# A change to a kernel

A Trainium2 kernel in raw Bass. Each change is traced through the code before it is run; then its result is given, and at the end why.

## The inputs

From the reference program:

~~~python
kernel_name = 'mk_gnn_preln_d1_gnn_r8_2a8192'
~~~

The reference program's inputs, by name, type and shape:

~~~text
x: float32 [12500, 256]
src: int32 [200000]
dst: int32 [200000]
edge_attr_32: float32 [200000, 32]
L0_gnn_W0: float32 [256, 256]
L0_gnn_a_src0: float32 [4, 64]
L0_gnn_a_dst0: float32 [4, 64]
L0_gnn_b0: float32 [256]
L0_gnn_W1: float32 [256, 256]
L0_gnn_a_src1: float32 [4, 64]
L0_gnn_a_dst1: float32 [4, 64]
L0_gnn_b1: float32 [256]
~~~

## The kernel

This version passes the check below. Parts that the changes do not touch are left out, as marked.

~~~python
from contextlib import ExitStack
import concourse.bass as bass
from concourse import mybir
ALU = mybir.AluOpType
ACT = mybir.ActivationFunctionType
AX = mybir.AxisListType
F32 = mybir.dt.float32
BF16 = mybir.dt.bfloat16
I32 = mybir.dt.int32
I16 = mybir.dt.int16
P = 128
BIG = 1.0e30
def wide(ap, axis, n):
    shape = list(ap.shape)
    return ap.unsqueeze(axis).broadcast_to(shape[:axis] + [n] + shape[axis:])
def two_layer_graph_attention(nc, x, src, dst, edge_attr, W0, a_src0, a_dst0, b0, W1, a_src1, a_dst1, b1, out):
    N, D = x.shape
    E = src.shape[0]
    H, C = a_src0.shape
    HC = H * C
    HW = C + 2
    ROW = H * HW
    KC = D // P
    SLOTS = 14
    CH = SLOTS * P
    CHUNKS = -(-E // CH)
    FULL = E // CH
    TAIL = E - FULL * CH
    NB = 4
    STEPS = -(-(CHUNKS + N // P) // (2 * NB)) * (2 * NB)
    HALF_STEPS = STEPS // 2
    NPAD = N + P
    CAP = 20000.0
    LEAST = 1.0e-30
    PARTS = [(0, 4), (4, 7), (7, 10), (10, SLOTS)]
    DVE_PARTS = 3
    assert CHUNKS == FULL + 1 and CHUNKS % NB == 0 and CHUNKS < P and D == HC and KC == 2 and N < CAP
    GROUP = 4
    GROUPS = N // (GROUP * P)
    REST = N - GROUPS * GROUP * P
    XB = 4
    TURNS = GROUPS // XB
    assert GROUPS % XB == 0 and P < REST <= 2 * P
    with ExitStack() as ctx:
        def sb(name, shape, dt=F32):
            return ctx.enter_context(nc.sbuf_tensor(name, shape, dt))
        def sem(name):
            return ctx.enter_context(nc.semaphore(name))
        def dram(name, shape, dt):
            return nc.dram_tensor(name, shape, dt, kind="Internal").ap()
        table = [dram("table0", [NPAD, ROW], F32), dram("table1", [NPAD, ROW], F32)]
        E_DST, E_FIRST, E_LAST, E_TURN, E_SRC = range(5)
        edges = dram("edges", [CHUNKS + 1, P, 5 * SLOTS], F32)
        dst_row = dram("dst_row", [CHUNKS + 1, CH], I16)
        M_A, M_B, M_X, M_Y = range(4)
        marks = dram("marks", [CHUNKS + 1, 4 * P], F32)
        act_pad = dram("act_pad", [NPAD, D], F32)
        bank = [ctx.enter_context(nc.psum_tensor(f"bank{i}", [P, 512], F32)) for i in range(8)]
        rows_all = sb("rows_all", [P, NB, SLOTS, ROW])
        G = [rows_all[:, u] for u in range(NB)]
        G4 = [g.rearrange("p t (h c) -> p t h c", h=H) for g in G]
        CR = CHUNKS + 1
        spare = rows_all[0:CR].rearrange("p u t c -> p (u t c)")
        edges_c = spare[:, 0:5 * CH].rearrange("c (p f t) -> c p f t", f=5, t=SLOTS)
        dst_c = spare[:, 5 * CH:6 * CH].bitcast(I32)
        src_c = spare[:, 6 * CH:7 * CH].bitcast(I32)
        cap_c = spare[:, 7 * CH:8 * CH]
        ident = sb("ident", [P, P])
        ones = sb("ones", [P, P])
        iota_i = sb("iota_i", [P, P], I32)
        iota_f = sb("iota_f", [P, P])
        node_i = sb("node_i", [P, 1], I32)
        node_f = sb("node_f", [P, 1])
# ... lines 74 to 100 left out
        F_BASE, F_HEIR, F_CHUNK, F_CLAMP = range(4)
        field = sb("field", [HALF_STEPS, 4, 2])
        steps = sb("steps", [P, 4, 2 * STEPS])
        T_CHUNK, T_BASE, T_CLAMP = range(3)
# ... lines 105 to 122 left out
        dloc = sb("dloc", [P, SLOTS])
        node = sb("node", [P, 1])
        onehot = [sb(f"onehot{k}", [P, SLOTS, P]) for k in range(2)]
# ... lines 126 to 128 left out
        PITCH = SLOTS + 1
# ... lines 130 to 134 left out
        RP = P + 3
        runs = sb("runs", [H, 2 * RP])
        carry = sb("carry", [H, 2, P])
# ... lines 138 to 142 left out
        logit = sb("logit", [P, 2, H, SLOTS])
        fall = sb("fall", [P, H, SLOTS])
        weight_1 = sb("weight_1", [P, H])
        weight_r = sb("weight_r", [P, H])
# ... lines 147 to 170 left out
        tail_y = sb("tail_y", [P, D])
        pad_ready, const_ready, cast_ready = sem("pad_ready"), sem("const_ready"), sem("cast_ready")
        w_landed, a_landed, bias_landed = sem("w_landed"), sem("a_landed"), sem("bias_landed")
        dst_landed, src_landed, base_landed = sem("dst_landed"), sem("src_landed"), sem("base_landed")
        base_ready, bases_done = sem("base_ready"), sem("bases_done")
        edges_ready, edges_stored = sem("edges_ready"), sem("edges_stored")
        wT_done, wT_copied, wa_done, w_ext_ready = sem("wT_done"), sem("wT_copied"), sem("wa_done"), sem("w_ext_ready")
        prep_step, edge_step = sem("prep_step"), sem("edge_step")
        steps_ready, fields_ready, fields_done = sem("steps_ready"), sem("fields_ready"), sem("fields_done")
        gathers_begun, aggr_begun, loads_begun = sem("gathers_begun"), sem("aggr_begun"), sem("loads_begun")
        stores_begun, carries_begun = sem("stores_begun"), sem("carries_begun")
        zero_stored = sem("zero_stored")
        tail_landed, tail_ready, tail_stored = sem("tail_landed"), sem("tail_ready"), sem("tail_stored")
        x_landed = [sem(f"x_landed{b}") for b in range(XB)]
        stats_done = [sem(f"stats_done{b}") for b in range(2)]
        mv_done = [sem(f"mv_done{b}") for b in range(2)]
        sdev_done = [sem(f"sdev_done{b}") for b in range(2)]
        rstd_done = [sem(f"rstd_done{b}") for b in range(2)]
        shift_done = [sem(f"shift_done{b}") for b in range(2)]
        normed = [sem(f"normed{b}") for b in range(2)]
        hnT_done = [sem(f"hnT_done{b}") for b in range(2)]
        hnT_copied = [sem(f"hnT_copied{b}") for b in range(2)]
        rows_done = [sem(f"rows_done{b}") for b in range(2)]
        rows_copied = [sem(f"rows_copied{b}") for b in range(2)]
        rows_stored = [sem(f"rows_stored{b}") for b in range(2)]
        step_sems = ("dloc_ready turn_ready node_ready onehotT_ready part0_ready rest_ready part1_ready parts_ready ad_done "
                     "value_ready ahead_ready behind_ready run_ready onehot_ready rowT_done prior_ready a_ready b_ready carry_ready "
                     "carryT_done of_node_ready known_ready reach_ready reached_ready max_ready pre_ready logit_ready fall_ready "
                     "w_ready wmax_ready act_weighted sum_done weight1_ready weightr_ready mmax_ready absent_ready emax_ready total_max_ready "
                     "self_z_ready old_z_ready max_z_ready node_l_ready node_d_ready no_old_ready old_max_ready least_max_ready share_ready old_part_ready own_part_ready "
                     "total_ready weight_ready inv_ready summed_ready mean_ready heir_ready old_done "
                     "act_ready actT_done actT_copied row_done row_copied y_ready").split()
        s = {n: sem(n) for n in step_sems}
        s["weighted"] = [sem(f"weighted{k}") for k in range(DVE_PARTS)]
        for n in "edge_landed mark_landed self_landed x2_landed landed".split():
            s[n] = [sem(f"{n}{u}") for u in range(NB)]
        s["dst_landed"] = [sem(f"dst_landed{k}") for k in range(2)]
        stored, act_stored = sem("stored"), sem("act_stored")
        from_one = [normed, hnT_done, rows_done, hnT_copied, rows_copied]
        block = ctx.enter_context(nc.Block())
        def group_rows(ap, q, size):
            return ap[bass.ds(q * (GROUP * P), size * P), :].rearrange("(t p) c -> p t c", p=P)
        class Group:
            def __init__(self, i, j):
                self.i, self.j = i, j
                self.q = i * XB + j
                self.xb, self.turn = j % XB, i + j // XB
                self.b, self.n = j % 2, i * (XB // 2) + j // 2
                self.last = isinstance(self.q, int) and self.q == GROUPS
                self.sizes = LAST if self.last else WHOLE
        class Step:
            def __init__(self, eng, L, r, rounds_, u, counts):
                self.L, self.u, self.r = L, u % NB, r
                self.eng, self.counts, self.at = eng, counts, u
                self.i = r + L * (rounds_ + 1) + u // NB if L else r + u // NB
                self.k = self.i * NB + self.u
                self.half = u % 2
            def done(self, back):
                at = self.at + NB + 1 - back
                if at not in self.counts:
                    value = self.k + (NB + 1 - back)
                    self.counts[at] = value if isinstance(value, int) else self.eng.snap(value)
                return self.counts[at]
            def landed(self, each):
                return self.i * each + each
# ... lines 236 to 238 left out
                def run(r, first, counts, n=4, skip=0):
                    body(*[None if j < skip or j >= n else Step(eng, L, r, rounds_, first + j, counts) for j in range(4)])
# ... lines 241 to 250 left out
        CONSTS, ALL_CONSTS = 10, 17
        WHOLE, LAST = [P] * GROUP, [P, REST - P]
        @block.sync
        def _(sp):
# ... lines 255 to 274 left out
            def load_group(g):
                if not g.last:
                    sp.dma_start(xg[g.xb][:], group_rows(x, g.q, GROUP)).then_inc(x_landed[g.xb], 16)
                else:
                    r = GROUPS * GROUP * P
                    sp.dma_start(xg[g.xb][:, 0, :], x[r:r + P, :]).then_inc(x_landed[g.xb], 16)
                    sp.dma_start(xg[g.xb][0:g.sizes[1], 1, :], x[r + P:N, :]).then_inc(x_landed[g.xb], 16)
# ... lines 282 to 292 left out
            for L in range(2):
                with nc.sync.Fori(0, rounds_ + 1) as r:
                    counts = {}
                    for u in range(NB):
                        t = Step(sp, L, r, rounds_, u, counts)
                        chunk = sp.value_load(steps_i[0:1, T_CHUNK, bass.ds(t.k, 1)], min_val=0, max_val=CHUNKS)
                        base = sp.value_load(steps_i[0:1, T_BASE, bass.ds(t.k, 1)], min_val=0, max_val=N)
                        sp.wait_ge(s["reach_ready"], t.done(4))
                        nc.sync.sem_inc(loads_begun, 1)
                        sp.dma_start(edge[u][:].rearrange("p f t -> p (f t)"),
# ... lines 303 to 317 left out
                        else:
                            sp.wait_ge(zero_stored, 16)
                            sp.wait_ge(rows_stored[0], 16 * (GROUPS // 2 + 2))
                            sp.wait_ge(rows_stored[1], 16 * (GROUPS // 2))
# ... lines 322 to 334 left out
        def _(pool):
            step = [0]
            def link(ins):
                step[0] += 1
                ins.then_inc(const_ready, 1)
                pool.wait_ge(const_ready, step[0])
# ... lines 341 to 360 left out
            link(nc.gpsimd.memset(zero[:], 0.0))
            pool.dma_start(table[0][N:NPAD, :], zero[:]).then_inc(zero_stored, 16)
            link(nc.gpsimd.memset(turn[:], -BIG))
            link(nc.gpsimd.memset(value[:], 0.0))
# ... lines 365 to 370 left out
            def then(ins):
                done[0] += 1
                ins.then_inc(edge_step, 1)
                pool.wait_ge(edge_step, done[0])
# ... lines 375 to 400 left out
            then(nc.gpsimd.tensor_tensor(m[:, M_Y, 0:P - 1], hi[:, 0:P - 1], lo[:, 1:P], ALU.subtract))
            nc.gpsimd.tensor_scalar(m[:], m[:], BIG, 1.0, ALU.mult, ALU.mult).then_inc(edges_ready, 1)
            def store_group(g):
                pool.wait_ge(rows_copied[g.b], g.n * GROUP + len(g.sizes) + 1)
                if not g.last:
                    pool.dma_start(group_rows(table[0], g.q, GROUP), row0[g.b][:]).then_inc(rows_stored[g.b], 16)
                else:
                    r = GROUPS * GROUP * P
                    pool.dma_start(table[0][r:r + P, :], row0[g.b][:, 0, :]).then_inc(rows_stored[g.b], 16)
                    pool.dma_start(table[0][r + P:N, :], row0[g.b][0:g.sizes[1], 1, :]).then_inc(rows_stored[g.b], 16)
# ... lines 411 to 417 left out
            for L in range(2):
# ... lines 419 to 424 left out
                with nc.gpsimd.Fori(0, rounds_ + 1) as r:
                    counts = {}
                    for u in range(NB):
                        t = Step(pool, L, r, rounds_, u, counts)
                        pool.wait_ge(s["sum_done"], t.done(4))
                        pool.wait_ge(s["edge_landed"][u], t.landed(16))
                        nc.gpsimd.sem_inc(gathers_begun, 1)
# ... lines 432 to 437 left out
        def _(act):
# ... lines 439 to 449 left out
            def norm_group(g):
                m = len(g.sizes)
                act.wait_ge(mv_done[g.b], g.n + 1)
                nc.scalar.activation(sdev[g.b][:, 0:m], mv[g.b][:, 0:m, 1], ACT.Sqrt, bias=eps[:, 0:1]).then_inc(sdev_done[g.b], 1)
                act.wait_ge(shift_done[g.b], g.n + 1)
                if not isinstance(g.q, int) or g.q > 1:
                    for k in range(2):
                        act.wait_ge(hnT_done[k], g.i * (XB // 2 * GROUP) + (g.j // 2 - 1) * GROUP + (g.b + 1) * GROUP // 2 + 1)
                for t, r in enumerate(g.sizes):
                    nc.scalar.activation(hn[g.b][0:r, t, :], xg[g.xb][0:r, t, :], ACT.Relu,
                                         bias=shift[g.b][0:r, t:t + 1], scale=rstd[g.b][0:r, t:t + 1]).then_inc(normed[g.b], 1)
            def move_rows(g):
                if not isinstance(g.n, int) or g.n > 0:
                    act.wait_ge(rows_stored[g.b], g.n * 16)
                for t, r in enumerate(g.sizes):
                    act.wait_ge(rows_done[t % 2], g.n * GROUP + g.b * GROUP // 2 + t // 2 + 1 + 1)
                    nc.scalar.activation(row0[g.b][0:r, t, :], bank[3 + t][0:r, 0:ROW], ACT.Identity).then_inc(rows_copied[g.b], 1)
# ... lines 467 to 480 left out
                    norm_group(Group(i, j + 1))
                    move_rows(Group(i, j))
            for j in range(XB):
                norm_group(Group(TURNS - 1, j + 1))
                move_rows(Group(TURNS - 1, j))
            move_rows(Group(TURNS, 0))
            act.wait_ge(steps_ready, 1)
            def weigh_last(t):
                t0, t1 = PARTS[DVE_PARTS]
                act.wait_ge(s["w_ready"], t.done(0))
                for j in range(t0, t1):
                    for h in range(H):
                        last = nc.scalar.activation(G4[t.u][:, j, h, 0:C], G4[t.u][:, j, h, 0:C], ACT.Copy,
                                                    scale=G4[t.u][:, j, h, C:C + 1])
                last.then_inc(s["act_weighted"], 1)
            def move_actT(t):
                if t.L == 0:
                    act.wait_ge(s["actT_done"], t.done(0))
                    act.wait_ge(s["row_done"], t.done(1))
                    nc.scalar.activation(act_oT[:], bank[6][:, 0:KC * P].rearrange("c (k n) -> c k n", n=P),
                                         ACT.Copy).then_inc(s["actT_copied"], 1)
            def shares(t):
                act.wait_ge(s["node_d_ready"], t.done(0))
                nc.scalar.activation(share[:], node_d[:], ACT.Exp).then_inc(s["share_ready"], 1)
                act.wait_ge(s["share_ready"], t.done(0))
                act.wait_ge(s["old_done"], t.done(0))
                act.wait_ge(s["total_ready"], t.done(1))
                for h in range(H):
                    last = nc.scalar.activation(old_part[:, h, :], bank[5][:, h * HW:h * HW + C + 1], ACT.Copy, scale=share[:, 1, h:h + 1])
                last.then_inc(s["old_part_ready"], 1)
                act.wait_ge(s["summed_ready"], t.done(1))
                for h in range(H):
                    last = nc.scalar.activation(own_part[:, h, :], self_row[t.u][:, h * HW:h * HW + C], ACT.Copy, scale=share[:, 0, h:h + 1])
                last.then_inc(s["own_part_ready"], 1)
            def exponentials(t):
                act.wait_ge(s["fall_ready"], t.done(0))
                nc.scalar.activation(G4[t.u][:, :, :, C].rearrange("p t h -> p h t"), fall[:], ACT.Exp).then_inc(s["w_ready"], 1)
            def gelu(t):
                act.wait_ge(s["mean_ready"], t.done(0))
                if t.L == 0:
                    act.wait_ge(s["actT_done"], t.done(2))
                else:
                    act.wait_ge(s["y_ready"], t.r * NB + t.at + 3)
                    act.wait_ge(act_stored, t.r * (NB * 16) + t.at * 16 + 16)
                nc.scalar.activation(act_o[t.half][:], mean_o[:], ACT.Gelu).then_inc(s["act_ready"], 1)
            def store(t):
                base = act.value_load(steps_i[0:1, T_BASE, bass.ds(t.k, 1)], min_val=0, max_val=N)
                if t.L == 0:
                    act.wait_ge(s["row_done"], t.done(0))
                    act.wait_ge(stored, t.k * 16 + 16)
                    nc.scalar.activation(row1[:], bank[7][:, 0:ROW], ACT.Copy).then_inc(s["row_copied"], 1)
                    act.wait_ge(s["row_copied"], t.done(0))
                    nc.scalar.sem_inc(stores_begun, 1)
                    act.dma_start(table[1][bass.ds(base, P), :], row1[:]).then_inc(stored, 16)
                else:
# ... lines 536 to 542 left out
                    nc.scalar.sem_inc(stores_begun, 1)
                    act.dma_start(act_pad[bass.ds(base, P), :], act_o[t.half][:]).then_inc(act_stored, 16)
            def act_body(earlier, before, now, after):
                if now:
# ... lines 547 to 559 left out
        def _(dve):
            step = [0]
            def link(ins):
                step[0] += 1
                ins.then_inc(prep_step, 1)
                dve.wait_ge(prep_step, step[0])
# ... lines 566 to 581 left out
            def find_windows():
                dve.wait_ge(bases_done, 1)
                dve.wait_ge(cast_ready, 1)
                link(nc.vector.tensor_copy(bases[:], bank[5][:, 0:CR]))
                link(nc.vector.tensor_tensor(gap[:], bases[:, 1:CR], bases[:, 0:CHUNKS], ALU.subtract))
                link(nc.vector.tensor_copy(gap_i[:], gap[:]))
                link(nc.vector.tensor_scalar(gap_i[:], gap_i[:], 7, None, ALU.arith_shift_right))
                link(nc.vector.tensor_copy(windows[:], gap_i[:]))
                link(nc.vector.tensor_scalar(windows[:], windows[:], 1.0, None, ALU.add))
                link(nc.vector.tensor_tensor_scan(upto[:], windows[:], windows[:], 0.0, ALU.add, ALU.bypass))
                link(nc.vector.tensor_tensor(prior[:], upto[:], windows[:], ALU.subtract))
# ... lines 593 to 636 left out
            def stats_group(g):
                dve.wait_ge(x_landed[g.xb], g.turn * 16 + 16 * (2 if g.last else 1))
                for t, r in enumerate(g.sizes):
                    last = nc.vector.bn_stats(stats[g.b][0:r, t, :], xg[g.xb][0:r, t, :])
                last.then_inc(stats_done[g.b], 1)
                dve.wait_ge(stats_done[g.b], g.n + 1)
                nc.vector.sem_inc(aggr_begun, 1)
                for t, r in enumerate(g.sizes):
                    last = nc.vector.bn_aggr(mv[g.b][0:r, t, :], stats[g.b][0:r, t, :])
                last.then_inc(mv_done[g.b], 1)
            def scales_group(g):
                dve.wait_ge(sdev_done[g.b], g.n + 1)
                m = len(g.sizes)
                nc.vector.reciprocal(rstd[g.b][:, 0:m], sdev[g.b][:, 0:m]).then_inc(rstd_done[g.b], 1)
                dve.wait_ge(rstd_done[g.b], g.n + 1)
                nc.vector.scalar_tensor_tensor(out=shift[g.b][:, 0:m], in0=mv[g.b][:, 0:m, 0], scalar=-1.0,
                                               in1=rstd[g.b][:, 0:m], op0=ALU.mult, op1=ALU.mult).then_inc(shift_done[g.b], 1)
            def copy_tile(g, t):
                k = t % 2
                done = g.n * GROUP + g.b * GROUP // 2 + t // 2
                dve.wait_ge(rows_done[k], done + 1)
                dve.wait_ge(hnT_done[k], done + 1 + 1)
                nc.vector.tensor_copy(hnT[k][:, :, 0:g.sizes[t]],
                                      bank[1 + k][:, 0:KC * P].rearrange("c (k n) -> c k n", n=P)[:, :, 0:g.sizes[t]]
                                      ).then_inc(hnT_copied[k], 1)
            def between(g, after):
                copy_tile(g, 0)
                stats_group(after)
                copy_tile(g, 1)
                scales_group(after)
                for t in range(2, GROUP):
                    copy_tile(g, t)
            stats_group(Group(0, 0))
            scales_group(Group(0, 0))
            with nc.vector.Fori(0, TURNS - 1) as i:
                for j in range(XB):
                    between(Group(i, j), Group(i, j + 1))
            for j in range(XB):
                between(Group(TURNS - 1, j), Group(TURNS - 1, j + 1))
            for t in range(len(LAST)):
                copy_tile(Group(TURNS, 0), t)
            dve.wait_ge(bias_landed, 32)
            def logits_of(u):
                return self_row[u][:].rearrange("p (h c) -> p c h", h=H)[:, C:HW, :]
            def one_hots_of_nodes(t):
                dve.wait_ge(s["edge_landed"][t.u], t.landed(16))
                dve.wait_ge(s["onehot_ready"], t.done(1))
                nc.vector.tensor_scalar(dloc[:], edge[t.u][:, E_DST, :], steps[:, F_BASE, bass.ds(t.k, 1)], None, ALU.subtract
                                        ).then_inc(s["dloc_ready"], 1)
                dve.wait_ge(s["onehotT_ready"], t.done(1))
                nc.vector.tensor_scalar(node[:], node_f[:], steps[:, F_BASE, bass.ds(t.k, 1)], None, ALU.add).then_inc(s["node_ready"], 1)
                dve.wait_ge(s["run_ready"], t.done(1))
                nc.vector.tensor_copy(turn[:, 0:H * PITCH].rearrange("p (h t) -> p h t", t=PITCH)[:, :, 1:SLOTS],
                                      wide(edge[t.u][:, E_TURN, 1:SLOTS], 1, H)).then_inc(s["turn_ready"], 1)
                dve.wait_ge(s["carry_ready"], t.done(1))
                nc.vector.tensor_copy(runs[:, 0:1], runs[:, P:P + 1]).then_inc(s["prior_ready"], 1)
                dve.wait_ge(s["dst_landed"][t.half], (t.i * 2 + t.u // 2) * 16 + 16)
                dve.wait_ge(s["node_ready"], t.done(0))
                dve.wait_ge(s["ad_done"], t.done(2))
                nc.vector.tensor_scalar(onehotT[t.half][:].rearrange("d t e -> d (t e)"), dst_b[t.half][:], node[:, 0:1], None, ALU.is_equal
                                        ).then_inc(s["onehotT_ready"], 1)
            def logit_parts(t):
                of = logits_of(t.u)
                dve.wait_ge(s["self_landed"][t.u], t.landed(16))
                dve.wait_ge(s["ad_done"], t.done(1))
                nc.vector.tensor_copy(logit_p[:, 0], of).then_inc(s["part0_ready"], 1)
                dve.wait_ge(s["part0_ready"], t.done(0))
                nc.vector.tensor_tensor(logit_r[:], of, logit_p[:, 0], ALU.subtract).then_inc(s["rest_ready"], 1)
                dve.wait_ge(s["rest_ready"], t.done(0))
                nc.vector.tensor_copy(logit_p[:, 1], logit_r[:]).then_inc(s["part1_ready"], 1)
                dve.wait_ge(s["part1_ready"], t.done(0))
                nc.vector.tensor_tensor(logit_p[:, 2], logit_r[:], logit_p[:, 1], ALU.subtract).then_inc(s["parts_ready"], 1)
            def weigh(t, part):
                t0, t1 = PARTS[part]
                if part == 0:
                    dve.wait_ge(s["w_ready"], t.done(0))
                    nc.vector.tensor_tensor(G4[t.u][:, :, :, C + 1].rearrange("p t h -> p h t"), G4[t.u][:, :, :, C].rearrange("p t h -> p h t"),
                                            value[:, 1, :, 0:SLOTS], ALU.mult).then_inc(s["wmax_ready"], 1)
                rows = G[t.u][:, t0:t1, :].rearrange("p t (h c) -> p (t h) c", h=H)
                nc.vector.tensor_tensor(rows[:, :, 0:C], rows[:, :, 0:C], rows[:, :, C:C + 1].broadcast_to([P, (t1 - t0) * H, C]), ALU.mult
                                        ).then_inc(s["weighted"][part], 1)
            def take_values(t):
                dve.wait_ge(s["landed"][t.u], t.landed(16 * SLOTS))
                dve.wait_ge(s["pre_ready"], t.done(1))
                nc.vector.tensor_copy(value[:, 0, :, 0:SLOTS], G4[t.u][:, :, :, C].rearrange("p t h -> p h t")).then_inc(s["value_ready"], 1)
            def scan_runs(t):
                flat = value[:, 0].rearrange("p h t -> p (h t)")
                size = H * PITCH
                dve.wait_ge(s["value_ready"], t.done(0))
                dve.wait_ge(s["turn_ready"], t.done(0))
                dve.wait_ge(s["rowT_done"], t.done(1))
                nc.vector.tensor_tensor_scan(ahead[:].rearrange("p h t -> p (h t)"), turn[:, 0:size], flat, 0.0, ALU.add, ALU.max
                                             ).then_inc(s["ahead_ready"], 1)
                nc.vector.tensor_tensor_scan(behind[:].rearrange("p h t -> p (h t)")[:, ::-1], turn[:, 1:size + 1][:, ::-1], flat[:, ::-1],
                                             0.0, ALU.add, ALU.max).then_inc(s["behind_ready"], 1)
            def one_hots_of_edges(t):
                dve.wait_ge(s["dloc_ready"], t.done(0))
                dve.wait_ge(s["sum_done"], t.done(2))
                nc.vector.tensor_tensor(onehot[t.half][:], wide(iota_f[:], 1, SLOTS), wide(dloc[:], 2, P), ALU.is_equal
                                        ).then_inc(s["onehot_ready"], 1)
            def run_maxima(t):
                dve.wait_ge(s["ahead_ready"], t.done(0))
                dve.wait_ge(s["behind_ready"], t.done(0))
                dve.wait_ge(s["known_ready"], t.done(1))
                nc.vector.tensor_tensor(run_max[:], ahead[:], behind[:], ALU.max).then_inc(s["run_ready"], 1)
            def scan_partitions(t):
                dve.wait_ge(s["mark_landed"][t.u], t.landed(16))
                dve.wait_ge(s["rowT_done"], t.done(0))
                dve.wait_ge(s["prior_ready"], t.done(0))
                nc.vector.tensor_tensor_scan(runs[:, 1:P + 1], mark[t.u][:, M_A, :], bank[1][0:H, 0:P], runs[:, 0:1], ALU.add, ALU.max
                                             ).then_inc(s["a_ready"], 1)
                nc.vector.tensor_tensor_scan(runs[:, RP - 1:RP - 1 + P][:, ::-1], mark[t.u][:, M_B, ::-1], bank[1][0:H, P:2 * P][:, ::-1],
                                             -BIG, ALU.add, ALU.max).then_inc(s["b_ready"], 1)
                dve.wait_ge(s["a_ready"], t.done(0))
                dve.wait_ge(s["b_ready"], t.done(0))
                dve.wait_ge(s["carryT_done"], t.done(1))
                nc.vector.tensor_tensor(carry[:], runs[:].rearrange("h (k g) -> h k g", k=2)[:, :, 0:P], mark[t.u][:, M_X:M_Y + 1, :], ALU.add
                                        ).then_inc(s["carry_ready"], 1)
            def node_shares(t):
                S = bank[3 + t.half][:, 0:ROW].rearrange("p (h c) -> p h c", h=H)
                own = logits_of(t.u)
                old = bank[5][:, 0:ROW].rearrange("p (h c) -> p h c", h=H)
                dve.wait_ge(s["old_done"], t.done(0))
                nc.vector.tensor_scalar(no_old[:], old[:, :, C], 0.0, -BIG, ALU.is_le, ALU.mult).then_inc(s["no_old_ready"], 1)
                dve.wait_ge(s["sum_done"], t.done(0))
                nc.vector.tensor_scalar(weight_1[:], S[:, :, C], LEAST, None, ALU.max).then_inc(s["weight1_ready"], 1)
                dve.wait_ge(s["no_old_ready"], t.done(0))
                nc.vector.tensor_tensor(old_max[:], old[:, :, C + 1], no_old[:], ALU.add).then_inc(s["old_max_ready"], 1)
                dve.wait_ge(s["weight1_ready"], t.done(0))
                nc.vector.reciprocal(weight_r[:], weight_1[:]).then_inc(s["weightr_ready"], 1)
                nc.vector.tensor_scalar(absent[:], S[:, :, C], LEAST, -BIG, ALU.is_lt, ALU.mult).then_inc(s["absent_ready"], 1)
                dve.wait_ge(s["weightr_ready"], t.done(0))
                nc.vector.tensor_tensor(mean_max[:], S[:, :, C + 1], weight_r[:], ALU.mult).then_inc(s["mmax_ready"], 1)
                dve.wait_ge(s["old_max_ready"], t.done(0))
                nc.vector.tensor_tensor(least_max[:], old_max[:], own[:, 0], ALU.max).then_inc(s["least_max_ready"], 1)
                dve.wait_ge(s["mmax_ready"], t.done(0))
                dve.wait_ge(s["absent_ready"], t.done(0))
                nc.vector.tensor_tensor(edge_max[:], mean_max[:], absent[:], ALU.add).then_inc(s["emax_ready"], 1)
                dve.wait_ge(s["node_l_ready"], t.done(1))
                nc.vector.tensor_tensor(node_z[:, 0], own[:, 0], own[:, 1], ALU.add).then_inc(s["self_z_ready"], 1)
                dve.wait_ge(s["emax_ready"], t.done(0))
                dve.wait_ge(s["least_max_ready"], t.done(0))
                nc.vector.tensor_tensor(total[:, :, C + 1], edge_max[:], least_max[:], ALU.max).then_inc(s["total_max_ready"], 1)
                nc.vector.tensor_tensor(node_z[:, 1], old_max[:], own[:, 1], ALU.add).then_inc(s["old_z_ready"], 1)
                dve.wait_ge(s["total_max_ready"], t.done(0))
                nc.vector.tensor_tensor(node_z[:, 2], total[:, :, C + 1], own[:, 1], ALU.add).then_inc(s["max_z_ready"], 1)
                dve.wait_ge(s["self_z_ready"], t.done(0))
                dve.wait_ge(s["old_z_ready"], t.done(0))
                dve.wait_ge(s["max_z_ready"], t.done(0))
                dve.wait_ge(s["node_d_ready"], t.done(1))
                nc.vector.scalar_tensor_tensor(out=node_l[:], in0=node_z[:], scalar=0.2, in1=node_z[:], op0=ALU.mult, op1=ALU.max
                                               ).then_inc(s["node_l_ready"], 1)
                dve.wait_ge(s["node_l_ready"], t.done(0))
                dve.wait_ge(s["share_ready"], t.done(1))
                nc.vector.tensor_tensor(node_d[:], node_l[:, 0:2], node_l[:, 2:3].broadcast_to([P, 2, H]), ALU.subtract).then_inc(s["node_d_ready"], 1)
            def logits_of_edges(t):
                dve.wait_ge(s["ad_done"], t.done(0))
                nc.vector.tensor_reduce(of_node[:].rearrange("p k h t -> p (k h) t"),
                                        bank[0][:, 0:SLOTS * 6 * H].rearrange("p (t q a) -> p a t q", q=3, a=2 * H),
                                        AX.X, ALU.add).then_inc(s["of_node_ready"], 1)
                dve.wait_ge(s["of_node_ready"], t.done(0))
                dve.wait_ge(s["run_ready"], t.done(0))
                nc.vector.tensor_tensor(known[:], run_max[:, :, 0:SLOTS], of_node[:, 0], ALU.max).then_inc(s["known_ready"], 1)
            def falls(t):
                dve.wait_ge(s["carryT_done"], t.done(0))
                nc.vector.tensor_tensor(reach[:], wide(edge[t.u][:, E_FIRST:E_LAST + 1, :], 2, H),
                                        wide(bank[2][:, 0:2 * H].rearrange("p (k h) -> p k h", k=2), 3, SLOTS), ALU.add
                                        ).then_inc(s["reach_ready"], 1)
                dve.wait_ge(s["reach_ready"], t.done(0))
                nc.vector.tensor_tensor(reached[:], reach[:, 0], reach[:, 1], ALU.max).then_inc(s["reached_ready"], 1)
                dve.wait_ge(s["reached_ready"], t.done(0))
                dve.wait_ge(s["known_ready"], t.done(0))
                dve.wait_ge(s["wmax_ready"], t.done(1))
                nc.vector.tensor_tensor(value[:, 1, :, 0:SLOTS], reached[:], known[:], ALU.max).then_inc(s["max_ready"], 1)
                dve.wait_ge(s["max_ready"], t.done(0))
                nc.vector.tensor_tensor(pre[:], value[:, :, :, 0:SLOTS], wide(of_node[:, 1], 1, 2), ALU.add).then_inc(s["pre_ready"], 1)
                dve.wait_ge(s["pre_ready"], t.done(0))
                nc.vector.scalar_tensor_tensor(out=logit[:], in0=pre[:], scalar=0.2, in1=pre[:], op0=ALU.mult, op1=ALU.max
                                               ).then_inc(s["logit_ready"], 1)
                dve.wait_ge(s["logit_ready"], t.done(0))
                dve.wait_ge(s["w_ready"], t.done(1))
                nc.vector.tensor_tensor(fall[:], logit[:, 0], logit[:, 1], ALU.subtract).then_inc(s["fall_ready"], 1)
            def node_means(t):
                S = bank[3 + t.half][:, 0:ROW].rearrange("p (h c) -> p h c", h=H)
                dve.wait_ge(s["old_part_ready"], t.done(0))
                nc.vector.tensor_tensor(total[:, :, 0:C + 1], old_part[:], S[:, :, 0:C + 1], ALU.add).then_inc(s["total_ready"], 1)
                nc.vector.tensor_scalar(heir[:, 0:1], node_f[:], steps[:, F_HEIR, bass.ds(t.k, 1)], None, ALU.is_equal).then_inc(s["heir_ready"], 1)
                dve.wait_ge(s["total_ready"], t.done(0))
                nc.vector.tensor_tensor(weight[:], total[:, :, C], share[:, 0], ALU.add).then_inc(s["weight_ready"], 1)
                dve.wait_ge(s["own_part_ready"], t.done(0))
                nc.vector.tensor_tensor(summed[:], total[:, :, 0:C], own_part[:], ALU.add).then_inc(s["summed_ready"], 1)
                dve.wait_ge(s["weight_ready"], t.done(0))
                nc.vector.reciprocal(inv[:], weight[:]).then_inc(s["inv_ready"], 1)
# ... lines 830 to 832 left out
                for h in range(H):
                    last = nc.vector.scalar_tensor_tensor(out=mean_o[:, h * C:(h + 1) * C], in0=summed[:, h, :], scalar=inv[:, h:h + 1],
                                                          in1=bias[:, t.L, h * C:(h + 1) * C], op0=ALU.mult, op1=ALU.add)
                last.then_inc(s["mean_ready"], 1)
            def residual(t):
                if t.L == 1:
                    dve.wait_ge(s["x2_landed"][t.u], t.r * 16 + (t.at // NB) * 16 + 16)
                    dve.wait_ge(s["act_ready"], t.done(0))
                    dve.wait_ge(stored, t.k * 16 + 16)
                    nc.vector.tensor_tensor(y_out[:], act_o[t.half][:], x_row[t.u][:], ALU.add).then_inc(s["y_ready"], 1)
            def dve_body(earlier, before, now, after):
                if after:
                    one_hots_of_nodes(after)
                    logit_parts(after)
                if now:
                    weigh(now, 0)
                if earlier:
                    residual(earlier)
                if after:
                    take_values(after)
                if now:
                    weigh(now, 1)
                if after:
                    scan_runs(after)
                if now:
                    weigh(now, 2)
                if after:
                    one_hots_of_edges(after)
                    run_maxima(after)
                    scan_partitions(after)
                if before:
                    node_shares(before)
                if after:
                    logits_of_edges(after)
                    falls(after)
                if before:
                    node_means(before)
            pipeline(nc.vector, dve_body)
            dve.wait_ge(tail_landed, 32)
            nc.vector.tensor_tensor(tail_y[:], tail_a[:], tail_x[:], ALU.add).then_inc(tail_ready, 1)
        @block.tensor
        def _(pe):
            pe.wait_ge(const_ready, CONSTS)
            pe.wait_ge(w_landed, 32)
            for L in range(2):
                for k in range(KC):
                    for j in range(KC):
                        last = nc.tensor.transpose(bank[1 + L][:, k * D + j * P:k * D + (j + 1) * P],
                                                   w_in[:, L, j, k * P:(k + 1) * P], ident[:])
                last.then_inc(wT_done, 1)
            pe.wait_ge(a_landed, 16 * 4 * H)
            pe.wait_ge(wT_copied, 2)
            for L in range(2):
                for j in range(KC):
                    for k in range(KC):
                        o0 = (L * KC + j) * 2 * H
                        last = nc.tensor.matmul(bank[0][:, o0:o0 + 2 * H], w_t[:, L, k, j * P:(j + 1) * P],
                                                a_blk[:, L, k, :], start=(k == 0), stop=(k == KC - 1))
            last.then_inc(wa_done, 1)
            pe.wait_ge(base_ready, 1)
            nc.tensor.matmul(bank[5][:, 0:CR], ones[0:1, :], base_f[:], start=True, stop=True).then_inc(bases_done, 1)
            pe.wait_ge(w_ext_ready, 1)
            pe.wait_ge(fields_ready, 1)
            for f in range(4):
                for j in range(2):
                    at = (f % 2) * STEPS + j * HALF_STEPS
                    last = nc.tensor.matmul(bank[7 * (1 - f // 2)][:, at:at + HALF_STEPS], field[:, f, j:j + 1].broadcast_to([HALF_STEPS, P]),
                                            ident[0:HALF_STEPS, 0:HALF_STEPS], start=True, stop=True)
            last.then_inc(fields_done, 1)
            def transpose_tile(g, t):
                k, r = t % 2, g.sizes[t]
                pe.wait_ge(hnT_copied[k], g.n * GROUP + g.b * GROUP // 2 + t // 2 + 1)
                pe.wait_ge(normed[g.b], g.n * GROUP + t + 1 + 1)
                for j in range(KC):
                    last = nc.tensor.transpose(bank[1 + k][:, j * P:j * P + r], hn[g.b][0:r, t, j * P:(j + 1) * P], ident[0:r, 0:r])
                last.then_inc(hnT_done[k], 1)
            def tile_rows(g, t):
                k, r = t % 2, g.sizes[t]
                if g.b == 0:
                    pe.wait_ge(rows_copied[1], g.n * GROUP + 1)
                else:
                    pe.wait_ge(rows_copied[0], g.n * GROUP + t + 1 + 1)
                pe.wait_ge(hnT_copied[k], g.n * GROUP + g.b * GROUP // 2 + t // 2 + 1 + 1)
                for j in range(KC):
                    last = nc.tensor.matmul(bank[3 + t][0:r, 0:ROW], hnT[k][:, j, 0:r], w_ext[:, 0, j, :],
                                            start=(j == 0), stop=(j == KC - 1))
                last.then_inc(rows_done[k], 1)
            def dense_group(g, after):
                for t in range(len(g.sizes)):
                    if t + 1 < len(g.sizes):
                        transpose_tile(g, t + 1)
                    elif after:
                        transpose_tile(after, 0)
                    tile_rows(g, t)
            transpose_tile(Group(0, 0), 0)
            with nc.tensor.Fori(0, TURNS) as i:
                for j in range(XB):
                    dense_group(Group(i, j), Group(i, j + 1))
# ... lines 931 to 934 left out
            def logits_to_edges(t):
                pe.wait_ge(s["onehotT_ready"], t.done(0))
                pe.wait_ge(s["parts_ready"], t.done(0))
                pe.wait_ge(s["of_node_ready"], t.done(1))
                w = 3 * 2 * H
                for j in range(SLOTS):
                    last = nc.tensor.matmul(bank[0][:, j * w:(j + 1) * w], onehotT[t.half][:, j, :],
                                            logit_p[:].rearrange("d q k h -> d (q k h)"), start=True, stop=True)
                last.then_inc(s["ad_done"], 1)
            def ends_to_rows(t):
                pe.wait_ge(s["ahead_ready"], t.done(0))
                pe.wait_ge(s["behind_ready"], t.done(0))
                pe.wait_ge(s["a_ready"], t.done(1))
                pe.wait_ge(s["b_ready"], t.done(1))
                nc.tensor.transpose(bank[1][0:H, 0:P], ahead[:, :, SLOTS - 1], ident[:])
                nc.tensor.transpose(bank[1][0:H, P:2 * P], behind[:, :, 0], ident[:]).then_inc(s["rowT_done"], 1)
            def carries_back(t):
                pe.wait_ge(s["carry_ready"], t.done(0))
                pe.wait_ge(s["reach_ready"], t.done(1))
                nc.tensor.sem_inc(carries_begun, 1)
                nc.tensor.transpose(bank[2][:, 0:H], carry[:, 0, :], ident[0:H, 0:H])
                nc.tensor.transpose(bank[2][:, H:2 * H], carry[:, 1, :], ident[0:H, 0:H]).then_inc(s["carryT_done"], 1)
            def sum_up(t, part):
                t0, t1 = PARTS[part]
                if part == 0:
                    pe.wait_ge(s["onehot_ready"], t.done(0))
                    pe.wait_ge(s["total_ready"], t.done(2))
                    pe.wait_ge(s["wmax_ready"], t.done(0))
                pe.wait_ge(s["act_weighted"] if part == DVE_PARTS else s["weighted"][part], t.done(0))
                for j in range(t0, t1):
                    last = nc.tensor.matmul(bank[3 + t.half][:, 0:ROW], onehot[t.half][:, j, :], G[t.u][:, j, :],
                                            start=(j == 0), stop=(j == SLOTS - 1))
                if part == DVE_PARTS:
                    last.then_inc(s["sum_done"], 1)
            def hand_over(t):
                pe.wait_ge(s["total_ready"], t.done(1))
                pe.wait_ge(s["heir_ready"], t.done(1))
                pe.wait_ge(s["old_part_ready"], t.done(1))
                nc.tensor.matmul(bank[5][:, 0:ROW], heir[:], total[:].rearrange("p h c -> p (h c)"), start=True, stop=True
                                 ).then_inc(s["old_done"], 1)
            def transpose_act(t):
                if t.L == 0:
                    pe.wait_ge(s["act_ready"], t.done(0))
                    pe.wait_ge(s["actT_copied"], t.done(1))
                    for j in range(KC):
                        last = nc.tensor.transpose(bank[6][:, j * P:(j + 1) * P], act_o[t.half][:, j * P:(j + 1) * P], ident[:])
                    last.then_inc(s["actT_done"], 1)
            def next_rows(t):
                if t.L == 0:
                    pe.wait_ge(s["actT_copied"], t.done(0))
                    pe.wait_ge(s["row_copied"], t.done(1))
                    for j in range(KC):
                        last = nc.tensor.matmul(bank[7][:, 0:ROW], act_oT[:, j, :], w_ext[:, 1, j, :],
                                                start=(j == 0), stop=(j == KC - 1))
                    last.then_inc(s["row_done"], 1)
# ... lines 990 to 1010 left out
_INS = ["x", "src", "dst", "edge_attr_32", "L0_gnn_W0", "L0_gnn_a_src0", "L0_gnn_a_dst0", "L0_gnn_b0",
        "L0_gnn_W1", "L0_gnn_a_src1", "L0_gnn_a_dst1", "L0_gnn_b1"]
_OUTS = [((12500, 256), "float32")]
def kernel(**inputs):
# ... lines 1015 to 1020 left out
    for name in _INS:
        a = _np.ascontiguousarray(inputs[name])
        arrays[f"in_{name}_dram"] = a
        args.append(nc.dram_tensor(f"in_{name}_dram", a.shape, _mybir.dt.from_np(a.dtype), kind="ExternalInput").ap())
    for i, (shape, dtype) in enumerate(_OUTS):
        dt = _mybir.dt.from_np(_np.dtype(dtype))
        args.append(nc.dram_tensor(f"out_{i}_dram", shape, dt, kind="ExternalOutput").ap())
# ... lines 1028 to 1032 left out
~~~

## The check

Each version is built for the chip and then run in the instruction-level simulator with its race detector on. The run must end, and the outputs must be finite and agree with the reference within bounds. A version can fail by a data race, a semaphore race, a deadlock, NaN or inf, wrong values, a read of memory that it has not written, or a refusal by the build. The simulator fills memory that was never written with NaN and refuses most reads of bytes that still belong to an earlier tile.

## Change 1, to the kernel above

~~~diff
--- before.py
+++ after.py
@@ -56,6 +56,9 @@
         marks = dram("marks", [CHUNKS + 1, 4 * P], F32)
         act_pad = dram("act_pad", [NPAD, D], F32)
         bank = [ctx.enter_context(nc.psum_tensor(f"bank{i}", [P, 512], F32)) for i in range(8)]
+        numbers = bank[1][:, 2 * P:3 * P]
+        carries = bank[1][:, 3 * P:3 * P + 2 * H]
+        edge_w = bank[2][:, 0:SLOTS * H]
         rows_all = sb("rows_all", [P, NB, SLOTS, ROW])
         G = [rows_all[:, u] for u in range(NB)]
         G4 = [g.rearrange("p t (h c) -> p t h c", h=H) for g in G]
@@ -179,7 +182,7 @@
         steps_ready, fields_ready, fields_done = sem("steps_ready"), sem("fields_ready"), sem("fields_done")
         gathers_begun, aggr_begun, loads_begun = sem("gathers_begun"), sem("aggr_begun"), sem("loads_begun")
         stores_begun, carries_begun = sem("stores_begun"), sem("carries_begun")
-        zero_stored = sem("zero_stored")
+        zero_stored, numbers_ready = sem("zero_stored"), sem("numbers_ready")
         tail_landed, tail_ready, tail_stored = sem("tail_landed"), sem("tail_ready"), sem("tail_stored")
         x_landed = [sem(f"x_landed{b}") for b in range(XB)]
         stats_done = [sem(f"stats_done{b}") for b in range(2)]
@@ -196,7 +199,7 @@
         step_sems = ("dloc_ready turn_ready node_ready onehotT_ready part0_ready rest_ready part1_ready parts_ready ad_done "
                      "value_ready ahead_ready behind_ready run_ready onehot_ready rowT_done prior_ready a_ready b_ready carry_ready "
                      "carryT_done of_node_ready known_ready reach_ready reached_ready max_ready pre_ready logit_ready fall_ready "
-                     "w_ready wmax_ready act_weighted sum_done weight1_ready weightr_ready mmax_ready absent_ready emax_ready total_max_ready "
+                     "w_ready wcol_ready wmax_ready act_weighted sum_done weight1_ready weightr_ready mmax_ready absent_ready emax_ready total_max_ready "
                      "self_z_ready old_z_ready max_z_ready node_l_ready node_d_ready no_old_ready old_max_ready least_max_ready share_ready old_part_ready own_part_ready "
                      "total_ready weight_ready inv_ready summed_ready mean_ready heir_ready old_done "
                      "act_ready actT_done actT_copied row_done row_copied y_ready").split()
@@ -487,7 +490,7 @@
             act.wait_ge(steps_ready, 1)
             def weigh_last(t):
                 t0, t1 = PARTS[DVE_PARTS]
-                act.wait_ge(s["w_ready"], t.done(0))
+                act.wait_ge(s["wcol_ready"], t.done(0))
                 for j in range(t0, t1):
                     for h in range(H):
                         last = nc.scalar.activation(G4[t.u][:, j, h, 0:C], G4[t.u][:, j, h, 0:C], ACT.Copy,
@@ -514,7 +517,9 @@
                 last.then_inc(s["own_part_ready"], 1)
             def exponentials(t):
                 act.wait_ge(s["fall_ready"], t.done(0))
-                nc.scalar.activation(G4[t.u][:, :, :, C].rearrange("p t h -> p h t"), fall[:], ACT.Exp).then_inc(s["w_ready"], 1)
+                nc.scalar.activation(edge_w.rearrange("p (t h) -> p h t", h=H), fall[:], ACT.Exp).then_inc(s["w_ready"], 1)
+                act.wait_ge(s["w_ready"], t.done(0))
+                nc.scalar.activation(G4[t.u][:, :, :, C], edge_w.rearrange("p (t h) -> p t h", h=H), ACT.Copy).then_inc(s["wcol_ready"], 1)
             def gelu(t):
                 act.wait_ge(s["mean_ready"], t.done(0))
                 if t.L == 0:
@@ -676,6 +681,8 @@
             for t in range(len(LAST)):
                 copy_tile(Group(TURNS, 0), t)
             dve.wait_ge(bias_landed, 32)
+            nc.vector.tensor_copy(numbers, iota_f[:]).then_inc(numbers_ready, 1)
+            dve.wait_ge(numbers_ready, 1)
             def logits_of(u):
                 return self_row[u][:].rearrange("p (h c) -> p c h", h=H)[:, C:HW, :]
             def one_hots_of_nodes(t):
@@ -710,10 +717,10 @@
                 t0, t1 = PARTS[part]
                 if part == 0:
                     dve.wait_ge(s["w_ready"], t.done(0))
-                    nc.vector.tensor_tensor(G4[t.u][:, :, :, C + 1].rearrange("p t h -> p h t"), G4[t.u][:, :, :, C].rearrange("p t h -> p h t"),
+                    nc.vector.tensor_tensor(G4[t.u][:, :, :, C + 1].rearrange("p t h -> p h t"), edge_w.rearrange("p (t h) -> p h t", h=H),
                                             value[:, 1, :, 0:SLOTS], ALU.mult).then_inc(s["wmax_ready"], 1)
                 rows = G[t.u][:, t0:t1, :].rearrange("p t (h c) -> p (t h) c", h=H)
-                nc.vector.tensor_tensor(rows[:, :, 0:C], rows[:, :, 0:C], rows[:, :, C:C + 1].broadcast_to([P, (t1 - t0) * H, C]), ALU.mult
+                nc.vector.tensor_tensor(rows[:, :, 0:C], rows[:, :, 0:C], wide(edge_w[:, t0 * H:t1 * H], 2, C), ALU.mult
                                         ).then_inc(s["weighted"][part], 1)
             def take_values(t):
                 dve.wait_ge(s["landed"][t.u], t.landed(16 * SLOTS))
@@ -732,7 +739,7 @@
             def one_hots_of_edges(t):
                 dve.wait_ge(s["dloc_ready"], t.done(0))
                 dve.wait_ge(s["sum_done"], t.done(2))
-                nc.vector.tensor_tensor(onehot[t.half][:], wide(iota_f[:], 1, SLOTS), wide(dloc[:], 2, P), ALU.is_equal
+                nc.vector.tensor_tensor(onehot[t.half][:], wide(numbers, 1, SLOTS), wide(dloc[:], 2, P), ALU.is_equal
                                         ).then_inc(s["onehot_ready"], 1)
             def run_maxima(t):
                 dve.wait_ge(s["ahead_ready"], t.done(0))
@@ -800,7 +807,7 @@
             def falls(t):
                 dve.wait_ge(s["carryT_done"], t.done(0))
                 nc.vector.tensor_tensor(reach[:], wide(edge[t.u][:, E_FIRST:E_LAST + 1, :], 2, H),
-                                        wide(bank[2][:, 0:2 * H].rearrange("p (k h) -> p k h", k=2), 3, SLOTS), ALU.add
+                                        wide(carries.rearrange("p (k h) -> p k h", k=2), 3, SLOTS), ALU.add
                                         ).then_inc(s["reach_ready"], 1)
                 dve.wait_ge(s["reach_ready"], t.done(0))
                 nc.vector.tensor_tensor(reached[:], reach[:, 0], reach[:, 1], ALU.max).then_inc(s["reached_ready"], 1)
@@ -849,6 +856,7 @@
                 if earlier:
                     residual(earlier)
                 if after:
+                    one_hots_of_edges(after)
                     take_values(after)
                 if now:
                     weigh(now, 1)
@@ -857,7 +865,6 @@
                 if now:
                     weigh(now, 2)
                 if after:
-                    one_hots_of_edges(after)
                     run_maxima(after)
                     scan_partitions(after)
                 if before:
@@ -946,20 +953,23 @@
                 pe.wait_ge(s["behind_ready"], t.done(0))
                 pe.wait_ge(s["a_ready"], t.done(1))
                 pe.wait_ge(s["b_ready"], t.done(1))
+                pe.wait_ge(s["reach_ready"], t.done(1))
+                pe.wait_ge(s["onehot_ready"], t.done(0))
                 nc.tensor.transpose(bank[1][0:H, 0:P], ahead[:, :, SLOTS - 1], ident[:])
                 nc.tensor.transpose(bank[1][0:H, P:2 * P], behind[:, :, 0], ident[:]).then_inc(s["rowT_done"], 1)
             def carries_back(t):
                 pe.wait_ge(s["carry_ready"], t.done(0))
                 pe.wait_ge(s["reach_ready"], t.done(1))
                 nc.tensor.sem_inc(carries_begun, 1)
-                nc.tensor.transpose(bank[2][:, 0:H], carry[:, 0, :], ident[0:H, 0:H])
-                nc.tensor.transpose(bank[2][:, H:2 * H], carry[:, 1, :], ident[0:H, 0:H]).then_inc(s["carryT_done"], 1)
+                nc.tensor.transpose(carries[:, 0:H], carry[:, 0, :], ident[0:H, 0:H])
+                nc.tensor.transpose(carries[:, H:2 * H], carry[:, 1, :], ident[0:H, 0:H]).then_inc(s["carryT_done"], 1)
             def sum_up(t, part):
                 t0, t1 = PARTS[part]
                 if part == 0:
                     pe.wait_ge(s["onehot_ready"], t.done(0))
                     pe.wait_ge(s["total_ready"], t.done(2))
                     pe.wait_ge(s["wmax_ready"], t.done(0))
+                    pe.wait_ge(s["wcol_ready"], t.done(0))
                 pe.wait_ge(s["act_weighted"] if part == DVE_PARTS else s["weighted"][part], t.done(0))
                 for j in range(t0, t1):
                     last = nc.tensor.matmul(bank[3 + t.half][:, 0:ROW], onehot[t.half][:, j, :], G[t.u][:, j, :],
~~~

### Trace

1. The hunks in order:
- New views: `numbers` is bank 1 columns 256:384, `carries` is bank 1 columns 384:384+2H, `edge_w` is bank 2 columns 0:14H.
- New semaphore `numbers_ready`, and a new name `wcol_ready` in `step_sems`.
- `weigh_last` waits `wcol_ready` instead of `w_ready`.
- `exponentials` writes Exp to bank 2 (`w_ready`), then a ScalarE Copy moves it to column C of G (`wcol_ready`).
- VectorE fills `numbers` once, before the edge loop.
- `weigh` reads the weights from `edge_w`.
- `one_hots_of_edges` reads `numbers` and moves ahead of `take_values`.
- `falls` reads `carries`.
- `ends_to_rows` gains waits for `reach_ready` done(1) and `onehot_ready` done(0).
- `carries_back` writes `carries`.
- `sum_up` part 0 waits `wcol_ready`.
Left out in whole or part: `act_body`, `pe_body`, `pipeline`, `spread_steps`, `list_steps`, `kernel`, and pieces of `node_means` and `store`.

2. Sizes. `bank[0][:, 0:SLOTS * 6 * H]` must fit 512 columns, so H is at most 6. With HC=256, H=4 and C=64 fit, giving ROW=264. Bank 1 then ends at 384+8=392 and bank 2 uses 56 columns. Both fit one 2 KiB bank.

3. Shapes. `edge_w[:, t0*H:t1*H]` has t outer and h inner. `rows` is `p (t h) c`, the same order. For part 0, `wide(..., 2, C)` is [128,16,64], which equals `rows[:, :, 0:C]`. Exp writes through `p (t h) -> p h t` against `fall` [P,H,14], and the Copy uses [P,14,H] on both sides. Shapes match.

4. Operand legality. VectorE may take only one tensor input from PSUM. The wmax product takes `edge_w` and `value` (SBUF). `weigh` takes G and `edge_w`. The one-hot takes `numbers` and `dloc`. `reach` takes `edge` and `carries`. Each has one PSUM input, and PSUM writes are fp32.

5. Does anything destroy `numbers`? The dense phase transposes only into columns 0:256 of bank 1. VectorE's last `copy_tile` for t=0 waits for the last of those, and then writes `numbers`. The edge loop's transposes write 0:128, 128:256 and 384:392. The Trainium skill's PSUM page says a first-matmul flag clears the bits over the bank and not the data, so columns 256:384 survive.

6. Bank 1 between TensorE and VectorE, for step t. VectorE reads `numbers`, and `onehot_ready`(t) follows. `ends_to_rows`(t) waits for that and for `reach_ready`(t-1), so neither the one-hot nor the `reach` read overlaps its writes. `scan_partitions`(t) waits `rowT_done`(t). `carries_back`(t) waits `carry_ready`(t), which VectorE issues after waiting `a_ready` and `b_ready`. `falls`(t) waits `carryT_done`(t). The VectorE work in between touches banks 0, 3/4 and 5. The next read of `numbers`, for t+1, comes after `falls`(t). The two engines alternate strictly on bank 1.

7. Could the moved one-hot deadlock? It waits `dloc_ready`(t), issued earlier in the same body, and `sum_done`(t-2). With after=t and now=t-1, all three VectorE weigh parts of t-2 ran in the previous body. For t=0 and t=1 the initial credit covers the wait. `node_shares`(t-2) in this same body needs that same sum anyway. The printed waits close no cycle; TensorE's order is left out.

8. The counts of `wcol_ready`: `done(0)` at k=0 is NB+1=5, so a credit of 4 must exist. The name sits in `step_sems` beside `w_ready`. The crediting lines are left out, so nothing is asserted about them.

9. Column C of G. Its old value is read by `take_values`(t), and `fall_ready`(t) is downstream of that read. The Copy waits `w_ready`(t) for its own input. `weigh_last` and `sum_up` part 0 wait `wcol_ready`. VectorE now writes only columns 0:C and C+1, so no bytes overlap. The refill of G waits `sum_done`.

10. Overwriting `edge_w`. Exp(t+1) waits `fall_ready`(t+1). VectorE issues that after `weigh`(t,2), and the queue is strict FIFO, so those reads precede it. The Copy(t) read precedes Exp(t+1) on ScalarE, which waits `wcol_ready`(t) in `weigh_last`(t) between the two. Writing bank 2 therefore meets no reader. TensorE no longer touches bank 2 in the loop, since `carries` moved away.

11. Do two engines read bank 2 together? After Exp, `w_ready` releases two parties: `act.wait_ge(s["w_ready"], t.done(0))` with the Copy that reads `edge_w`, and `dve.wait_ge(s["w_ready"], t.done(0))` with the product that reads `edge_w`, followed by `weigh` part 0. VectorE does not wait `wcol_ready` before these, and ScalarE waits for no VectorE read. Both cover all 128 partitions of bank 2.

12. Could an indirect chain order them? `wcol_ready` is waited only by ScalarE in `weigh_last` and TensorE in `sum_up`(t,0). The latter also waits for `wmax_ready`(t), so the product cannot be downstream of it. Before `weigh`(t,0), VectorE runs `one_hots_of_nodes`(t+1) and `logit_parts`(t+1), whose waits concern older steps, DMAs and `ad_done`; none carries the Copy of step t. The pair is unordered on every step.

13. Is read against read harmless? The bytes agree, so an ordinary race rule is satisfied. The Trainium skill's PSUM page says otherwise for banks: ScalarE-read with VectorE-read in one bank and quadrant raises a collision and gives wrong data. In the printed edge loop the older shared reader, bank 5, is ordered: ScalarE's `old_part` waits for `share_ready`, downstream of VectorE's bank 5 reads. Bank 2 is the printed edge-loop place that breaks this discipline.

14. Weighing. Values, shapes, the bank 1 traffic and the write ordering all hold. The remaining fault is the unordered ScalarE and VectorE reads of bank 2 after `w_ready`, first at step 0. The forecast is a PSUM bank conflict. The doubt is whether the detector counts two reads; if it does not, the version should pass.

Verdict before the run: it fails with a data race (chance of passing: 46 in 100).

### Result

The version failed with a data race.

~~~text
PsumBankConflict: PSUM bank conflict (core 0): DVE READ(bank2) and the earlier Activation READ(bank2) both use PSUM bank 2, partitions 0-31, and nothing orders them: the earlier instruction is Activation instruction #248 and engine DVE is only synchronized with Activation instructions through #247.
Prior Instruction I-1742 : ACT Activation wait:S[w_ready]>=5 out=[dt.float32@rows_all_set+64:[[14784, 128], [66, 56]]] in=[dt.float32@bank2_set:[[512, 128], [1, 56]], 0, 1, 0] func=ActivationFunctionType.Copy  update:S[wcol_ready]++1
Current Instruction I-3720 : DVE TensorTensor wait:S[w_ready]>=5 out=[dt.float32@rows_all_set+65:[[14784, 128], [66, 4], [264, 14]]] in=[dt.float32@bank2_set:[[512, 128], [1, 4], [4, 14]], dt.float32@value_set+60:[[120, 128], [15, 4], [1, 14]]] op=AluOpType.mult  update:S[wmax_ready]++1
~~~

## Trying a fix

Steps 11 to 13 found this fault. ScalarE's Copy, I-1742, Activation instruction #248, and VectorE's wmax product, I-3720, both wait only for w_ready>=5, so VectorE is synchronized through #247, the Exp. Part 0 of `weigh` has to wait for the Copy's `wcol_ready`, which also covers the later parts.

~~~diff
--- before.py
+++ after.py
@@ -717,5 +717,5 @@
                 t0, t1 = PARTS[part]
                 if part == 0:
-                    dve.wait_ge(s["w_ready"], t.done(0))
+                    dve.wait_ge(s["wcol_ready"], t.done(0))
                     nc.vector.tensor_tensor(G4[t.u][:, :, :, C + 1].rearrange("p t h -> p h t"), edge_w.rearrange("p (t h) -> p h t", h=H),
                                             value[:, 1, :, 0:SLOTS], ALU.mult).then_inc(s["wmax_ready"], 1)
~~~

The product and all three `weigh` parts now follow the Copy, and Exp of the next step still follows them through `fall_ready`. The Copy needs only `w_ready`, so the wait closes no cycle. The count rests on the left-out crediting lines, which likely treat `wcol_ready` like `w_ready`. The left-out order of TensorE's body could still hide a deadlock with the moved one-hot or the new waits; passing is more likely. Chance of passing: 86 in 100.

The patched version passed the check.

The run confirms that the wait for `wcol_ready` removes the conflict, and that the likely credit and the left-out TensorE order, on both of which the forecast guessed, hold in the check; the patched version was not run on a chip. The patch cures the fault. It gives up the overlap of the Copy with the product and part 0. By the printed code, letting `weigh` read column C from SBUF after the same wait should also do, though it takes back that part of the change; this form was not run.

## Why change 1 failed

The message and the Trainium skill's PSUM page give the deciding rule: two engines may not use one bank and quadrant unordered, even if both read. Before the change the weights lay in SBUF, so VectorE's products and ScalarE's scale reads of them shared no PSUM bank. A chip would be harmed too when the reads overlap: the page reports a collision error and mostly wrong data. The chip case of this kernel is not run.

The trace in hindsight. Steps 11 to 13 decided it.

Step 12 is false in part: the waits before `weigh`(t,0) "concern older steps, DMAs and `ad_done`". They also include `node_ready`, `part0_ready`, `rest_ready` and `part1_ready` of step t+1 at `t.done(0)`. VectorE raises all four itself, so the conclusion stands.

Step 7 and the body order in steps 10 and 12 rest on the left-out `pipeline`. Step 8's credit is left out. The patched version settles for the checker the credit, the bank 1 ordering, operand legality and the absence of a deadlock. The message confirms H=4 and the row length 264. The doubt in step 14 is settled: the detector counts two reads.

To carry over. When a value moves from SBUF to PSUM, check that every two accesses of its bank and quadrant by different engines are ordered against each other, reads against reads included and whatever the columns, since such accesses collide when they overlap in time. One semaphore that releases readers on both ScalarE and VectorE does not order them.
